# One-hot and key-comparison operands moved into PSUM, exact second-pass window widths, and re-paced list compaction in the two-layer RGCN kernel

A Trainium2 kernel in Tile, reviewed for correctness before it was run.

## The reference

~~~python
import numpy as np
import jax
import jax.numpy as jnp
def _softmax(x, axis=-1):
    return jax.nn.softmax(x, axis=axis)
def _gelu(x):
    return jax.nn.gelu(x, approximate=True)
def _silu(x):
    return jax.nn.silu(x)
def _sigmoid(x):
    return jax.nn.sigmoid(x)
def _layernorm(x, axis=-1, eps=1e-05):
    m = jnp.mean(x, axis=axis, keepdims=True)
    v = jnp.var(x, axis=axis, keepdims=True)
    return (x - m) / jnp.sqrt(v + eps)
def _scatter_add(tgt, idx, src, axis=0):
    return tgt.at[idx].add(src)
def _segment_sum(src, seg, n):
    return jax.ops.segment_sum(src, seg, n)
kernel_name = 'mk_gnn_resnorm_d1_gnn_r8_82d4e1'
def setup_inputs(seed: int=0):
    np.random.seed(seed)
    _w = jnp.asarray
    def _rec_inputs():
        import jax
        import jax.numpy as jnp
        _gk = jax.random.key(seed)
        x = -0.000202 + 1 * jax.random.normal(jax.random.fold_in(_gk, 1), (12500, 128), jnp.float32)
        src = jax.random.randint(jax.random.fold_in(_gk, 2), (200000,), 0, 12500, jnp.int32)
        dst = jax.random.randint(jax.random.fold_in(_gk, 3), (200000,), 0, 12500, jnp.int32)
        _o = jnp.argsort(dst, stable=True)
        src = src[_o]
        dst = dst[_o]
        edge_attr_42 = 0.000171677 + 1.0001 * jax.random.normal(jax.random.fold_in(_gk, 11), (200000, 42), jnp.float32)
        edge_weight = jax.random.uniform(jax.random.fold_in(_gk, 13), (200000,), jnp.float32, 0.0, 0.999998)
        node_vec = jax.random.uniform(jax.random.fold_in(_gk, 14), (12500,), jnp.float32, 0.0, 0.999994)
        return (x, src, dst, edge_attr_42, edge_weight, node_vec)
    x, src, dst, edge_attr_42, edge_weight, node_vec = _rec_inputs()
    def _L0_gnn_setup():
        import jax, jax.numpy as jnp
        import numpy as np
        NODE_EMB_DIM = 16
        NUM_REL = 10
        def _rgcn_layer(x, src, dst, edge_type, w_rel, root, bias):
            N = x.shape[0]
            seg = dst * NUM_REL + edge_type
            xs = x[src]
            sums = jax.ops.segment_sum(xs, seg, num_segments=N * NUM_REL)
            cnt = jax.ops.segment_sum(jnp.ones(seg.shape, x.dtype), seg, num_segments=N * NUM_REL)
            mean = (sums / jnp.maximum(cnt, 1.0)[:, None]).reshape(N, NUM_REL, -1)
            return jnp.einsum('nrd,rdo->no', mean, w_rel) + x @ root + bias
        key = jax.random.key(seed)
        ks = jax.random.split(key, 10)
        N, E, C = (6250, 100000, 128)
        s = 1.0 / np.sqrt(C).astype(np.float32)
        x = jax.random.normal(ks[0], (N, C), jnp.float32)
        last_update = jax.random.uniform(ks[1], (N,), jnp.float32)
        t = jax.random.uniform(ks[2], (E,), jnp.float32)
        msg = jax.random.normal(ks[3], (E, 2 * NODE_EMB_DIM + NUM_REL), jnp.float32)
        w_rel1 = jax.random.normal(ks[4], (NUM_REL, C, C), jnp.float32) * s
        root1 = jax.random.normal(ks[5], (C, C), jnp.float32) * s
        b1 = jnp.zeros((C,), jnp.float32)
        w_rel2 = jax.random.normal(ks[6], (NUM_REL, C, C), jnp.float32) * s
        root2 = jax.random.normal(ks[7], (C, C), jnp.float32) * s
        b2 = jnp.zeros((C,), jnp.float32)
        edge_index = jax.random.randint(ks[8], (2, E), 0, N, dtype=jnp.int32)
        return dict(x=x, last_update=last_update, t=t, msg=msg, w_rel1=w_rel1, root1=root1, b1=b1, w_rel2=w_rel2, root2=root2, b2=b2, edge_index=edge_index)
    _L0_gnn_all = _L0_gnn_setup()
    _L0_gnn_in = {k: v for k, v in _L0_gnn_all.items() if k in ('w_rel1', 'root1', 'b1', 'w_rel2', 'root2', 'b2')}
    del _L0_gnn_all
    return {'x': x, 'src': src, 'dst': dst, 'edge_attr_42': edge_attr_42, 'edge_weight': edge_weight, 'node_vec': node_vec, 'L0_gnn_w_rel1': _L0_gnn_in['w_rel1'], 'L0_gnn_root1': _L0_gnn_in['root1'], 'L0_gnn_b1': _L0_gnn_in['b1'], 'L0_gnn_w_rel2': _L0_gnn_in['w_rel2'], 'L0_gnn_root2': _L0_gnn_in['root2'], 'L0_gnn_b2': _L0_gnn_in['b2']}
def reference(x, src, dst, edge_attr_42, edge_weight, node_vec, L0_gnn_w_rel1, L0_gnn_root1, L0_gnn_b1, L0_gnn_w_rel2, L0_gnn_root2, L0_gnn_b2):
    import jax
    import jax.numpy as jnp
    def _L0_gnn_ref(x, last_update, t, msg, w_rel1, root1, b1, w_rel2, root2, b2, edge_index):
        import jax, jax.numpy as jnp
        import numpy as np
        NODE_EMB_DIM = 16
        NUM_REL = 10
        def _rgcn_layer(x, src, dst, edge_type, w_rel, root, bias):
            N = x.shape[0]
            seg = dst * NUM_REL + edge_type
            xs = x[src]
            sums = jax.ops.segment_sum(xs, seg, num_segments=N * NUM_REL)
            cnt = jax.ops.segment_sum(jnp.ones(seg.shape, x.dtype), seg, num_segments=N * NUM_REL)
            mean = (sums / jnp.maximum(cnt, 1.0)[:, None]).reshape(N, NUM_REL, -1)
            return jnp.einsum('nrd,rdo->no', mean, w_rel) + x @ root + bias
        src, dst = (edge_index[0], edge_index[1])
        edge_type = jnp.argmax(msg[:, NODE_EMB_DIM:-NODE_EMB_DIM], axis=1).astype(jnp.int32)
        h = jax.nn.relu(_rgcn_layer(x, src, dst, edge_type, w_rel1, root1, b1))
        return _rgcn_layer(h, src, dst, edge_type, w_rel2, root2, b2)
    edge_index = jnp.stack([src, dst])
    x = _layernorm(x + _L0_gnn_ref(x, node_vec, edge_weight, edge_attr_42, L0_gnn_w_rel1, L0_gnn_root1, L0_gnn_b1, L0_gnn_w_rel2, L0_gnn_root2, L0_gnn_b2, edge_index), axis=-1)
    return x
_drawn_inputs = setup_inputs
def setup_inputs(seed=0):
    import zlib
    import numpy as np
    out = dict(_drawn_inputs(seed))
    spreads = {'L0_gnn_b1': (0.0, 0.1), 'L0_gnn_b2': (0.0, 0.386)}
    factors = {}
    for name, (base, spread) in spreads.items():
        noise = np.random.default_rng([zlib.crc32(name.encode()), seed]).standard_normal(out[name].shape)
        drawn = base * np.exp(spread * noise) if base else spread * noise
        out[name] = jnp.asarray(drawn.astype(out[name].dtype))
    for name, factor in factors.items():
        out[name] = (out[name] * factor).astype(out[name].dtype)
    return out
~~~

## The kernel before

This version passed the check below.

Parts that the change does not touch are left out, as marked.

~~~python
from contextlib import ExitStack
import concourse.bass as bass
import concourse.tile as tile
from concourse import bass_isa, mybir
from concourse.bass import ds
from concourse.masks import make_identity
from concourse._compat import with_exitstack
F32 = mybir.dt.float32
BF16 = mybir.dt.bfloat16
I32 = mybir.dt.int32
AF = mybir.ActivationFunctionType
ALU = mybir.AluOpType
AX = mybir.AxisListType
PSUM = bass.MemoryType.PSUM
DRAM = bass.MemoryType.DRAM
DVE = mybir.EngineType.DVE
SP = mybir.EngineType.SP
P = 128
NREL = 10
EMB = 16
RS = 32
WN = 12
KW = NREL * WN
WIDE = (17, 25, 33, 40, 48)
WZ = WIDE[-1]
SPREAD = 64
G = 16
QB = 4
GB = 6
OB = 6
GQ = 8
AHEAD = 2
BEHIND = 2
LAND = 2
DB = 8
Q = 32
L = 40
CT = 128
YB = 512
RN = 2 * YB
RW = RN + WZ
RT = 11
KSEEN = (1, 17)
READY = 5
LOW = 1 << 13
OFF = 80
W = 128
GT = 125
EPS = 1e-5
FAR = 1 << 20
@with_exitstack
def rgcn_resnorm_kernel(ctx: ExitStack, tc: tile.TileContext, x, src, dst, attr, w_rel1, root1, b1,
                        w_rel2, root2, b2, out):
    nc = tc.nc
    N, C = x.shape
    E = src.shape[0]
    D = attr.shape[1]
    CE = CT * P
    NT = -(-E // P)
    NCH = -(-NT // CT)
    parts = [(t, min(QB, NT - t)) for t in range(0, NT, QB)]
    NPT = len(parts)
    CP = CT // QB
    NPAD = N + W
    starts = list(range(0, N - YB - 2 * P, YB))
    starts += list(range(starts[-1] + YB, N, P))
    NBLK = len(starts)
# ... lines 68 to 75 left out
    HALF = NT * P - E
    STEP = P * N // E
# ... lines 78 to 84 left out
    NR = (NT - QB * (finished_in(K0) + READY)) // RT
    T0 = NT - RT * NR
    ER = RT * P
    assert NR <= P and T0 <= 2 * CT and ER < 2048 and 2048 * LOW <= 1 << 24
    epochs = []
    for k in range(K0, K1 + 1):
        r = max(0, -(-(QB * (finished_in(k) + READY) - T0) // RT))
        assert r < NR and (not epochs or epochs[-1][1] < r)
        epochs.append((k, r))
    rows_of = [(k, r, (epochs + [(0, NR)])[i + 1][1]) for i, (k, r) in enumerate(epochs)]
    first_seen = {k: T0 + RT * r for k, r in epochs}
    def table_of(t):
        e = max(i for i, (_, r) in enumerate(epochs) if T0 + RT * r <= t)
        return e % 2
    room, groups, slots = {}, [], 0
    for k, a, b in rows_of:
        f = starts[k + 1] / N
        cap = min(ER, int(ER * (1 - f) + 5 * (ER * f * (1 - f)) ** 0.5) + 1)
        cuts = [(a, b, cap)] if b < NR else [(a, b - 1, cap), (b - 1, b, cap)]
        for a, b, cap in cuts:
            if b == NR:
                cap += -(slots + cap) % P
            groups.append((a, b, cap, slots))
            for r in range(a, b):
                room[r] = (slots, cap)
                slots += cap
    assert slots % P == 0 and all(cap <= ER for _, _, cap, _ in groups)
    NT2 = slots // P
    row_of_slot = [r for r in range(NR) for _ in range(room[r][1])]
    def floor_of(t):
        return starts[sum(done_after(k) <= t for k in range(NBLK - 1))]
    def bounds(t):
        return max(0, t * STEP - OFF, floor_of(t)), min(N - 1, t * STEP + OFF)
    def bounds2(u):
        a, b = row_of_slot[u * P], row_of_slot[u * P + P - 1]
        return STEP * (T0 + RT * a) - OFF, min(N - 1, STEP * (T0 + RT * (b + 1)) + OFF)
    def width2(u):
        r = row_of_slot[u * P + P - 1]
        f = 1 - starts[max(k for k, a in epochs if a <= r) + 1] / N
        return min(w for w in WIDE if w >= 11.6 / f + 1)
    const = ctx.enter_context(tc.tile_pool(name="const", bufs=1))
    dram = ctx.enter_context(tc.tile_pool(name="dram", bufs=1, space=DRAM))
    fin = ctx.enter_context(tc.tile_pool(name="fin", bufs=1))
    small = ctx.enter_context(tc.tile_pool(name="small", bufs=2))
    ps_f = ctx.enter_context(tc.tile_pool(name="ps_f", bufs=2, space=PSUM))
    hD = dram.tile([N, C], F32, name="hD")
    hT = dram.tile([C, N], F32, name="hT")
    XH = [dram.tile([N, 2 * C], F32, name=f"XH{i}") for i in range(2)]
    T2 = dram.tile([C, N], F32, name="T2")
    KD = dram.tile([1, L + NT * P + L], F32, name="KD")
    CN = dram.tile([1, NT * P], F32, name="CN")
    LA = dram.tile([1, NT2 * P], F32, name="LA")
    LK = dram.tile([1, NT2 * P], F32, name="LK")
    counts = dram.tile([RS, NPAD], F32, name="counts")
    fast = ctx.enter_context(ExitStack())
    keep = fast.enter_context(tc.tile_pool(name="keep", bufs=1))
    rows_ = fast.enter_context(tc.tile_pool(name="rows", bufs=2))
    gpool = fast.enter_context(tc.tile_pool(name="gpool", bufs=GB))
    dpool = fast.enter_context(tc.tile_pool(name="dpool", bufs=OB))
    first_layer = ExitStack()
    ps_z = first_layer.enter_context(tc.tile_pool(name="ps_z", bufs=5, space=PSUM))
    ps_c = first_layer.enter_context(tc.tile_pool(name="ps_c", bufs=1, space=PSUM))
    prep = first_layer.enter_context(tc.tile_pool(name="prep", bufs=1))
    eqp = first_layer.enter_context(tc.tile_pool(name="eqp", bufs=2))
    ident = const.tile([P, P], F32, name="ident")
    make_identity(nc, ident)
    idxE = keep.tile([P, NT], I32, name="idxE")
    keyE = keep.tile([P, NT], F32, name="keyE")
    wE = keep.tile([P, NT], F32, name="wE")
    seenE = keep.tile([P, NT - T0], F32, name="seenE")
    cc = keep.tile([P, 2, NREL, RW], F32, name="cc")
# ... lines 156 to 167 left out
    def early(c, ins):
        if c < 1:
            tc.keep_in_program_order(ins)
            if first_index:
                tc.add_manual_dep(ins.ins, first_index.ins.name, behind, reason="the first gather waits for it")
        return ins
    def later(ins):
        for f in ahead:
            tc.add_manual_dep(ins.ins, f.ins.name, behind, reason="the first counts wait for it")
    def turned(t, c, shift=0):
# ... lines 178 to 180 left out
        pt = ps_f.tile([P, YB], F32, name="pf")
# ... lines 182 to 186 left out
    def sources_in(c):
        p = chunk_rows(c)
        s_i = prep.tile([P, P], I32, name="s_i")
        rows_from(s_i, src, c, 0, P)
        return s_i
    def sources_turned(c, s_i):
        p = chunk_rows(c)
        s_f = prep.tile([P, P], F32, name="s_f")
# ... lines 195 to 200 left out
    columns = const.tile([P, W], F32, name="columns")
    nc.gpsimd.iota(columns, pattern=[[1, W]], base=0, channel_multiplier=0,
                   allow_small_or_imprecise_dtypes=True)
    iota = columns
    pads = const.tile([P, L + 1], I32, name="pads")
    nc.gpsimd.iota(pads, pattern=[[1, L + 1]], base=FAR, channel_multiplier=0)
    lane = const.tile([P, P], F32, name="lane")
    nc.gpsimd.iota(lane, pattern=[[1, P]], base=0, channel_multiplier=P,
                   allow_small_or_imprecise_dtypes=True)
    even = keep.tile([NCH, CT], F32, name="even")
    nc.gpsimd.iota(even, pattern=[[STEP, CT]], base=0, channel_multiplier=STEP * CT,
                   allow_small_or_imprecise_dtypes=True)
    wide = keep.tile([P, NREL, WZ], F32, name="wide")
    nc.gpsimd.iota(wide, pattern=[[SPREAD, NREL], [1, WZ]], base=0, channel_multiplier=0,
                   allow_small_or_imprecise_dtypes=True)
    place = const.tile([P, 1], F32, name="place")
    nc.gpsimd.iota(place, pattern=[[0, 1]], base=0, channel_multiplier=1, allow_small_or_imprecise_dtypes=True)
    low = const.tile([P, 1], F32, name="low")
    nc.gpsimd.iota(low, pattern=[[0, 1]], base=16 * (STEP * T0 - OFF), channel_multiplier=16 * STEP * RT,
                   allow_small_or_imprecise_dtypes=True)
    riota = const.tile([P, NREL], F32, name="riota")
    nc.vector.tensor_scalar(riota, iota[:, :NREL], -1.0, float(NREL), op0=ALU.mult, op1=ALU.add)
    identb = const.tile([P, P], BF16, name="identb")
    nc.vector.tensor_copy(identb, ident)
    eps = const.tile([P, 1], F32, name="eps")
    nc.vector.memset(eps, EPS)
    own = const.tile([P, P], F32, name="own")
    first = float(chunk_rows(NCH - 1) * P) - 0.5
    nc.vector.tensor_scalar(own, lane, first + HALF, None, op0=ALU.is_gt)
    nc.vector.tensor_scalar(lane, lane, first, None, op0=ALU.is_lt)
    nc.vector.tensor_tensor(own, own, lane, op=ALU.add)
    fl = const.tile([P, 1], F32, name="fl")
    nc.vector.memset(fl, 0.0)
    negs = const.tile([1, HALF], F32, name="negs")
# ... lines 235 to 237 left out
    flag_i = const.tile([1, 1], I32, name="flag_i")
    b_i = keep.tile([NCH, CT], I32, name="b_i")
# ... lines 240 to 244 left out
    def places():
        off = keep.tile([NCH, CT], F32, name="off")
        early(0, nc.vector.tensor_tensor(off, b_i, even, op=ALU.subtract))
        b_f = keep.tile([NCH, CT], F32, name="b_f")
        lows = keep.tile([NCH, CT], F32, name="lows")
        early(0, nc.vector.memset(lows, 0.0))
        for size in (YB, P):
            for k in range(NBLK - 1):
                if done_after(k) < NT and starts[k + 1] - starts[k] == size:
                    early(0, nc.vector.scalar_tensor_tensor(lows, even, STEP * done_after(k) - 0.5, lows,
                                                            op0=ALU.is_gt, op1=ALU.add))
            if size == YB:
                early(0, nc.vector.tensor_scalar(lows, lows, float(YB // P), None, op0=ALU.mult))
# ... lines 258 to 267 left out
        worst = keep.tile([NCH, 1], F32, name="worst")
        nc.vector.tensor_reduce(worst, off, axis=AX.X, op=ALU.max)
        nc.vector.tensor_tensor(fl[:NCH], fl[:NCH], worst, op=ALU.max)
    seen_below = keep.tile([P, 1], F32, name="seen_below")
    rooms = keep.tile([P, 1], F32, name="rooms")
    def row_limits():
# ... lines 274 to 276 left out
        some = keep.tile([P, 1], F32, name="some")
# ... lines 278 to 286 left out
    def weights_in():
        for l, (wr, ro, bi) in enumerate(((w_rel1, root1, b1), (w_rel2, root2, b2))):
            t = const.tile([P, NREL, C], F32, name=f"w{l}")
            later(nc.sync.dma_start(t, wr.rearrange("r d o -> d r o")))
            wsb.append(t)
            t = const.tile([P, C], F32, name=f"root{l}")
            later(nc.sync.dma_start(t, ro))
            rsb.append(t)
            t = const.tile([P, 1], F32, name=f"b{l}")
            later(nc.sync.dma_start(t, bi.rearrange("(c o) -> c o", o=1)))
            bsb.append(t)
    def argmax(c, ty, v, p, n, pool, ri, top):
        early(c, nc.vector.tensor_reduce(top[:p], v, axis=AX.X, op=ALU.max))
        eq = pool.tile([P, n, NREL], F32, name="eq")
        nc.vector.tensor_tensor(eq[:p], v, top[:p, :, None].to_broadcast([p, n, NREL]), op=ALU.is_equal)
        nc.vector.tensor_tensor(eq[:p], eq[:p], ri[:p, None, :].to_broadcast([p, n, NREL]), op=ALU.mult)
        nc.vector.tensor_reduce(top[:p], eq[:p], axis=AX.X, op=ALU.max)
        nc.vector.tensor_scalar(ty, top[:p], -1.0, float(NREL), op0=ALU.mult, op1=ALU.add)
    def attributes_in(c, q):
        p = chunk_rows(c)
        n = p - 1 if c == NCH - 1 else p
        m = prep.tile([P, Q * D], F32, name=f"m{q % 2}")
# ... lines 309 to 314 left out
    def types_in(c):
        p = chunk_rows(c)
        last = c == NCH - 1
        d_i = prep.tile([P, P + L + 1], I32, name="d_i")
# ... lines 319 to 325 left out
        return d_i, prep.tile([P, P], F32, name="ty"), [attributes_in(c, q) for q in range(2)]
    def types_part(c, got, q):
        p = chunk_rows(c)
        argmax(c, got[1][:p, q * Q:(q + 1) * Q], got[2][q][:p].rearrange("p (j d) -> p j d", d=D)[:, :, EMB:EMB + NREL],
               p, Q, prep, riota, prep.tile([P, Q], F32, name="top"))
        if q + 2 < P // Q:
            got[2].append(attributes_in(c, q + 2))
    def types_out(c, got):
# ... lines 334 to 337 left out
        d_f = prep.tile([P, P + L + 1], F32, name="d_f")
        early(c, nc.vector.tensor_copy(d_f[:p], d_i[:p]))
        k = prep.tile([P, P], F32, name="k")
        nc.vector.scalar_tensor_tensor(k[:p], d_f[:p, :P], 16.0, ty[:p], op0=ALU.mult, op1=ALU.add)
        o = L + c * CE
        nc.sync.dma_start(KD[0, o:o + n * P].rearrange("(p e) -> p e", e=P), k[:n])
# ... lines 344 to 346 left out
    def keys_turned(c, got, d_f):
        p = chunk_rows(c)
        key = prep.tile([P, P], F32, name="key")
        nc.vector.tensor_scalar(key[:p], d_f[:p, :P], d_f[:p, 0:1], None, op0=ALU.subtract)
        nc.vector.scalar_tensor_tensor(key[:p], got[1][:p], float(WN), key[:p], op0=ALU.mult, op1=ALU.add)
        return turned(key, c)
    def checked(c, d_f):
        p = chunk_rows(c)
        bad = prep.tile([P, P], F32, name="bad")
        far = prep.tile([P, P], F32, name="far")
        nc.vector.tensor_tensor(bad[:p], d_f[:p, 1:P + 1], d_f[:p, :P], op=ALU.is_lt)
        nc.vector.tensor_tensor(far[:p], d_f[:p, L + 1:], d_f[:p, :P], op=ALU.is_equal)
        nc.vector.tensor_tensor(bad[:p], bad[:p], far[:p], op=ALU.max)
        f = prep.tile([P, 2], F32, name="f")
        nc.vector.tensor_reduce(f[:p, 0:1], bad[:p], axis=AX.X, op=ALU.max)
        nc.vector.tensor_tensor(f[:p, 1:2], d_f[:p, P - 1:P], d_f[:p, 0:1], op=ALU.subtract)
        nc.vector.tensor_scalar(f[:p, 1:2], f[:p, 1:2], float(WN) - 0.5, None, op0=ALU.is_gt)
        nc.vector.tensor_reduce(f[:p, 0:1], f[:p], axis=AX.X, op=ALU.max)
        nc.vector.tensor_tensor(fl[:p], fl[:p], f[:p, 0:1], op=ALU.max)
    def window_of(c):
        t0 = max(0, c * CT - 1)
        p = min(NT, (c + 1) * CT - 1) - t0 if c < NCH - 1 else NT - t0
        return t0, p, p - 1 if c == NCH - 1 else p
    def keys_in(c):
        t0, p, n = window_of(c)
        kh = prep.tile([P, P + 2 * L], F32, name="kh")
        d = nc.sync.dma_start(kh[:n], bass.AP(KD.tensor, KD.offset + t0 * P, [[P, n], [1, P + 2 * L]]))
        if c == 0:
            ahead.append(d)
        if n < p:
            nc.sync.dma_start(kh[n:p], bass.AP(KD.tensor, KD.offset + E - P, [[P, 1], [1, P + 2 * L]]))
        return kh
    def same(c, kh, d):
        p = window_of(c)[1]
        R = P + L
        eq = eqp.tile([P, DB, R], BF16, name="eqb")
        fore = bass.AP(kh.tensor, kh.offset + d, [[kh.ap[0][0], p], [1, DB], [1, R]])
        nc.vector.tensor_tensor(eq[:p], kh[:p, None, :R].to_broadcast([p, DB, R]), fore, op=ALU.is_equal)
        return eq
    def summed_up(c, eq, d, pc):
        p = window_of(c)[1]
        R = P + L
        if d == 1:
            pc = ps_c.tile([P, 4, P], F32, name="pc")
        for k in range(0, DB, 4):
            nc.tensor.matmul(pc[:p], identb[:p, :p], eq[:p, k:k + 4, L:], start=(d + k == 1), stop=False)
            back = bass.AP(eq.tensor, eq.offset + k * R + L - d - k, [[eq.ap[0][0], p], [R - 1, 4], [1, P]])
            nc.tensor.matmul(pc[:p], identb[:p, :p], back, start=False, stop=(d + k + 3 == L))
        return pc
    def weights_turned(c, pc):
        t0, p, n = window_of(c)
        cn = prep.tile([P, P], F32, name="cn")
        wp = prep.tile([P, P], F32, name="wp")
        nc.vector.tensor_reduce(cn[:p], pc[:p].rearrange("p k e -> p e k"), axis=AX.X, op=ALU.add)
        nc.vector.tensor_scalar(cn[:p], cn[:p], 1.0, None, op0=ALU.add)
        nc.vector.reciprocal(wp[:p], cn[:p])
        if c == NCH - 1:
            nc.vector.tensor_tensor(wp[:p], wp[:p], own[:p], op=ALU.mult)
        nc.sync.dma_start(CN[0, t0 * P:(t0 + n) * P].rearrange("(p e) -> p e", e=P), cn[:n])
        if n < p:
            nc.sync.dma_start(CN[:, E - P + HALF:E], cn[n:p, HALF:])
        return turned(wp, c, 1)
    def weights_out(c, at):
        to_edges(wE, at, c)
        _, t0, p = at
        for k, r, s in rows_of:
            a, b = max(t0, T0 + RT * r), min(t0 + p, T0 + RT * s)
            if a < b:
                nc.vector.scalar_tensor_tensor(seenE[:, a - T0:b - T0], idxE[:, a:b], float(starts[k + 1]) - 0.5,
                                               wE[:, a:b], op0=ALU.is_lt, op1=ALU.mult)
    def prepared(c):
        got = types_in(c)
        s_i = sources_in(c + 1) if c + 1 < NCH else None
        yield 2
        if s_i is not None:
            at = sources_turned(c + 1, s_i)
        types_part(c, got, 0)
# ... lines 424 to 465 left out
    zero = const.tile([P, YB], F32, name="zero")
    def rows_in(k):
        last = "e" if k == NBLK - 1 else ""
        xb = fin.tile([P, len(block(k)[2]) if last else 4, C], F32, name="xb" + last)
        rows_dma(xb, x, k, False)
        return xb
    def features_in(k, l, xb):
        n0, n, subs = block(k)
        last = "e" if k == NBLK - 1 else ""
        fT = fin.tile([P, (len(subs) if last else 4) * P], F32, name="fT" + last)
# ... lines 476 to 478 left out
        pt = ps_f.tile([P, YB], F32, name="pf")
# ... lines 480 to 483 left out
    def summed(fT, k, l):
        n0, n, subs = block(k)
        po = ps_f.tile([P, YB], F32, name="pf")
# ... lines 487 to 489 left out
    def shifted(po, k, l):
        n = block(k)[1]
        a = fin.tile([P, YB], F32, name="a")
        nc.scalar.activation(a[:, :n], po[:, :n], AF.Identity if l else AF.Relu, bias=bsb[l])
        return a
    def block_rows(a, k, l):
        n0, n, subs = block(k)
        pr = ps_f.tile([P, 4, C], F32, name="pf")
        for t, h in subs:
            nc.tensor.transpose(pr[:h, t, :], a[:, t * P:t * P + h], ident)
        if not l:
            nc.sync.dma_start(hT[:, n0:n0 + n], a[:, :n])
            hb = fin.tile([P, 4, C], F32, name="hb")
# ... lines 503 to 509 left out
    def normed(k, xb, pr):
        v = fin.tile([P, 4, C], F32, name="v")
        mv = small.tile([P, 4, 2], F32, name="mv")
        rstd = small.tile([P, 4], F32, name="rstd")
# ... lines 514 to 516 left out
        for t, h in subs:
            st = small.tile([P, nc.vector.BN_STATS_DIM], F32, name="st")
# ... lines 519 to 523 left out
        o = fin.tile([P, 4, C], F32, name="o")
# ... lines 525 to 528 left out
    HELD = "clamped to a node on the chip"
    def cleared(l, k, h):
        n0, n, _ = block(k)
        o = n0 % RN
        H = NREL // 2
# ... lines 534 to 541 left out
    def projected(k, l, last, po=None, more=True):
        n0, n, _ = block(k)
        o = n0 % RN
        if po is None:
            po = ps_f.tile([P, YB], F32, name="pf")
# ... lines 547 to 559 left out
    def ones(keys, cols, n, w):
        oh = dpool.tile([P, YB], F32, name="oh")
# ... lines 562 to 588 left out
    class Later:
# ... lines 590 to 593 left out
        def run(self, t):
            while True:
# ... lines 596 to 598 left out
                for d in now:
                    self.due.remove(d)
                    d[1](t)
        def job(self, t, g, unit):
            def step(t):
                wait = next(g, None)
                if wait is not None:
                    self.at(t + wait * unit, step)
            self.at(t, step)
    ALL, ONE, TWO = slice(0, 2), slice(0, 1), slice(1, 2)
    END = 1 << 30
# ... lines 610 to 618 left out
    def layer_1():
# ... lines 620 to 624 left out
        def finish(k, t):
# ... lines 626 to 635 left out
            def rows_out(_):
                pr = ps_f.tile([P, 4, C], F32, name="pf")
# ... lines 638 to 640 left out
                hb = fin.tile([P, 4, C], F32, name="hb")
# ... lines 642 to 650 left out
            def second(_):
                n0, n, _ = block(k)
                po = projected(k, 1, (rsb[1], a), more=both)
                t2 = fin.tile([P, YB], F32, name="v")
# ... lines 655 to 657 left out
            if reused:
                todo.at(t + u, lambda t: cleared(0, k, 0))
                todo.at(t + 2 * u, lambda t: cleared(0, k, 1))
            todo.at(t + 3 * u, second)
            if both:
                todo.at(t + 4 * u, lambda t: cleared(1, k, 0))
# ... lines 664 to 673 left out
        fTs[0] = features_in(0, 0, xbs[0])
        jobs = Later()
        for c in range(1, NCH):
            jobs.job(max(0, (c - 1) * CP - 3) * QB, prepared(c), QB)
        for b in range(2):
            for i, a in enumerate(range(0, N, 2 * YB)):
                jobs.at((1 + (i + b * 13) * 2) * QB, lambda t, b=b, a=a: table_rows(b, a))
        for i, a in enumerate(range(0, NREL * RW, YB)):
            def wipe(t, a=a):
                m = min(YB, NREL * RW - a)
                nc.scalar.activation(cc[:, 1].rearrange("p r n -> p (r n)")[:, a:a + m], zero[:, :m], AF.Copy)
            jobs.at((2 + i) * QB, wipe)
        for p in range(-AHEAD, NPT + BEHIND):
            if p + AHEAD < NPT:
                t0, n = parts[p + AHEAD]
                ohs[p + AHEAD] = ones(keyE[:, t0:t0 + n], columns, n, WN)
            if p < 0:
                continue
            t = p * QB
            if p < NPT:
                t0, n = parts[p]
                g = gpool.tile([P, GQ * C], F32, name="g")
                oh = ohs.pop(p)
                zps[p] = []
                for j in range(n):
# ... lines 699 to 709 left out
                for j in range(n):
                    i = t0 + j
                    if j % 2 == 0:
                        zps[p].append(ps_z.tile([P, YB], F32, name="zp"))
                    zp, a = zps[p][-1], j % 2 * 2 * KW
                    for l in range(2 if i >= T0 else 1):
                        nc.tensor.matmul(zp[:, a + l * KW:a + (l + 1) * KW], g[:, (2 * j + l) * C:(2 * j + l + 1) * C],
                                         oh[:, j * KW:(j + 1) * KW], start=True, stop=True)
            if p == NPT - CP // 4:
                xbs[NBLK - 1] = rows_in(NBLK - 1)
                fTs[NBLK - 1] = features_in(NBLK - 1, 0, xbs[NBLK - 1])
            jobs.run(t)
            q = p - BEHIND
            if q >= 0:
                t0, n = parts[q]
                if t0 % CT == 0:
                    row = rows_.tile([1, CT], I32, name="row")
# ... lines 727 to 748 left out
    for a in range(0, NREL * RW, YB):
        m = min(NREL * RW - a, YB)
        nc.scalar.activation(flat[:, a:a + m], zero[:, :m], AF.Copy)
    got = types_in(0)
    for q in range(P // Q):
        types_part(0, got, q)
    d_f = types_out(0, got)
    kh = keys_in(0)
    to_edges(keyE, keys_turned(0, got, d_f), 0)
    checked(0, d_f)
    pc = None
    for d in range(1, L + 1, DB):
        pc = summed_up(0, same(0, kh, d), d, pc)
    weights_out(0, weights_turned(0, pc))
    places()
    row_limits()
# ... lines 765 to 768 left out
    comp = fast.enter_context(tc.tile_pool(name="comp", bufs=1))
    ps_m = fast.enter_context(tc.tile_pool(name="ps_m", bufs=1, space=PSUM))
    ps_y = fast.enter_context(tc.tile_pool(name="ps_y", bufs=3, space=PSUM))
    idxB = comp.tile([P, NT2], I32, name="idxB")
    keyB = comp.tile([P, NT2], F32, name="keyB")
    wB = comp.tile([P, NT2], F32, name="wB")
    rowB = comp.tile([1, NT2], I32, name="rowB")
    def brought_together():
        PADS = 1024
        spans_ = {}
        at = 0
        for name, m in (("A", ER), ("X", PADS + ER), ("Y", PADS + ER), ("K", ER), ("S", ER), ("V", ER)):
            spans_[name] = flat[:NR, at:at + m]
            at += m
        assert at <= NREL * RW
        A, X, Y, K, S, V = (spans_[n] for n in "AXYKSV")
        Si = S.bitcast(I32)
        real = E - (NT - RT) * P
        nc.vector.memset(Si[:, real:], -1)
        for to, a, o in ((Si, src, 0), (A, CN, 0), (K, KD, L)):
            whole = NR - 1 if to is Si else NR
            nc.sync.dma_start(to[:whole], bass.AP(a.tensor, a.offset + o + T0 * P, [[ER, whole], [1, ER]]))
            if whole < NR:
                nc.sync.dma_start(to[whole:NR, :real], bass.AP(a.tensor, a.offset + o + (NT - RT) * P, [[ER, 1], [1, real]]))
        nc.scalar.activation(X[:, :YB], zero[:NR], AF.Copy)
        nc.scalar.activation(X[:, YB:PADS], zero[:NR], AF.Copy)
        nc.scalar.activation(Y[:, :YB], zero[:NR], AF.Copy)
        nc.scalar.activation(Y[:, YB:PADS], zero[:NR], AF.Copy)
        nc.vector.tensor_scalar(V, Si, seen_below[:NR], None, op0=ALU.is_ge)
        nc.vector.scalar_tensor_tensor(A, Si, 128.0, A, op0=ALU.mult, op1=ALU.add)
        nc.vector.tensor_scalar(X[:, PADS:], V, -1.0, 1.0, op0=ALU.mult, op1=ALU.add)
        f = comp.tile([P, 2], F32, name="fB")
        nc.vector.tensor_reduce(f[:NR, 0:1], V, axis=AX.X, op=ALU.add)
        nc.vector.tensor_tensor(f[:NR, 1:2], f[:NR, 0:1], rooms[:NR], op=ALU.is_gt)
        nc.vector.tensor_tensor(fl[:NR], fl[:NR], f[:NR, 1:2], op=ALU.max)
        nc.vector.tensor_scalar(K, K, low[:NR], 0.0, op0=ALU.subtract, op1=ALU.max)
        yield 0
        a, b = X, Y
        for s in range(11):
            m = 1 << s
            nc.vector.tensor_tensor(b[:, PADS:], a[:, PADS:], a[:, PADS - m:PADS + ER - m], op=ALU.add)
            a, b = b, a
            if s % 2:
                yield 1 if s > 6 else 0
        nc.vector.scalar_tensor_tensor(b[:, PADS:], a[:, PADS:], float(LOW), K, op0=ALU.mult, op1=ALU.add)
        d0, d1 = a[:, PADS:].bitcast(I32), b[:, PADS:].bitcast(I32)
        nc.vector.tensor_tensor(d0, b[:, PADS:], V, op=ALU.mult)
        yield 1
        for s in range(11):
            m = 1 << s
            go = ps_m.tile([P, 3 * YB], I32, name="go")[:NR, :ER]
            nc.vector.tensor_scalar(go, d0, LOW << s, None, op0=ALU.bitwise_and)
            nc.vector.scalar_tensor_tensor(d1, go, 0.5, d0, op0=ALU.is_lt, op1=ALU.mult)
            yield 1
            nc.vector.copy_predicated(d1[:, :ER - m], go[:, m:], d0[:, m:])
            nc.vector.copy_predicated(A[:, :ER - m], go[:, m:], A[:, m:])
            d0, d1 = d1, d0
            yield 1
        nc.gpsimd.iota(S, pattern=[[1, ER]], base=0, channel_multiplier=0, allow_small_or_imprecise_dtypes=True)
        nc.vector.tensor_scalar(d0, d0, LOW - 1, None, op0=ALU.bitwise_and)
        nc.vector.scalar_tensor_tensor(A, S, f[:NR, 0:1], A, op0=ALU.is_lt, op1=ALU.mult)
        yield 1
        for r, s, cap, to in groups:
            nc.sync.dma_start(LA[0, to:to + (s - r) * cap].rearrange("(r e) -> r e", e=cap), A[r:s, :cap])
        nc.vector.tensor_scalar(V, S, f[:NR, 0:1], float(LOW - 1), op0=ALU.is_ge, op1=ALU.mult)
        nc.vector.tensor_tensor(V, V, d0, op=ALU.max)
        nc.vector.tensor_scalar(V, V, low[:NR], None, op0=ALU.add)
        for r, s, cap, to in groups:
            nc.sync.dma_start(LK[0, to:to + (s - r) * cap].rearrange("(r e) -> r e", e=cap), V[r:s, :cap])
        yield 1
        for c in range(-(-NT2 // P)):
            yield from listed(c)
    def listed(c):
        u0 = c * P
        p = min(P, NT2 - u0)
        la = comp.tile([P, P], F32, name="la")
        lk = comp.tile([P, P], F32, name="lk")
        for to, a in ((la, LA), (lk, LK)):
            nc.sync.dma_start(to[:p], bass.AP(a.tensor, a.offset + u0 * P, [[P, p], [1, P]]))
        yield 1
        li = comp.tile([P, P], I32, name="li")
        s_f = comp.tile([P, P], F32, name="bs_f")
        nc.vector.tensor_copy(li[:p], la[:p])
        si = comp.tile([P, P], I32, name="si")
        nc.vector.tensor_scalar(si[:p], li[:p], 7, None, op0=ALU.arith_shift_right)
        nc.vector.tensor_copy(s_f[:p], si[:p])
        ps = ps_f.tile([P, YB], F32, name="pf")
        nc.tensor.transpose(ps[:, :p], s_f[:p], ident[:p, :p])
        ki = comp.tile([P, P], I32, name="ki")
        dn = comp.tile([P, P], F32, name="dn")
        nc.vector.tensor_copy(ki[:p], lk[:p])
        nc.vector.tensor_scalar(si[:p], ki[:p], 4, None, op0=ALU.arith_shift_right)
        b = comp.tile([P, 4], F32, name="bB")
        bi = comp.tile([P, 1], I32, name="biB")
        nc.vector.tensor_reduce(b[:p, 0:1], si[:p], axis=AX.X, op=ALU.min)
        nc.vector.tensor_copy(bi[:p], b[:p, 0:1])
        nc.vector.tensor_scalar(bi[:p], bi[:p], RN - 1, None, op0=ALU.bitwise_and)
# ... lines 866 to 868 left out
        key = comp.tile([P, P], F32, name="keyb")
        nc.vector.scalar_tensor_tensor(key[:p], ki[:p], float(SPREAD), dn[:p], op0=ALU.mult, op1=ALU.add)
        yield 1
        nc.vector.tensor_copy(idxB[:, u0:u0 + p], ps[:, :p])
        pk = ps_f.tile([P, YB], F32, name="pf")
        nc.tensor.transpose(pk[:, :p], key[:p], ident[:p, :p])
        v = comp.tile([P, P], F32, name="vB")
# ... lines 876 to 887 left out
        w = comp.tile([P, P], F32, name="wb")
# ... lines 889 to 893 left out
        pw = ps_f.tile([P, YB], F32, name="pf")
# ... lines 895 to 898 left out
    def flagged():
        pf = ps_f.tile([P, YB], F32, name="pf")
        nc.tensor.transpose(pf[0:1, :P], fl, ident)
        flag_f = const.tile([1, 1], F32, name="flag_f")
        nc.vector.tensor_reduce(flag_f, pf[0:1, :P], axis=AX.X, op=ALU.max)
        nc.vector.tensor_copy(flag_i, flag_f)
    def layer_2():
# ... lines 906 to 933 left out
        def fetched(k):
            if k < NBLK and k not in xbs:
# ... lines 936 to 938 left out
                fTs[k] = fin.tile([P, (len(subs) if last else 4) * P], F32, name="fT" + last)
                nc.sync.dma_start(fTs[k][:, :n], T2[:, n0:n0 + n])
        def finish(k, i):
            todo.run(END)
            fetched(k)
            u = 4 if i < len(order) else 0
            folded(TWO, k, WZ)
            n = block(k)[1]
            po = projected(k, 1, (ident, fTs[k]))
            a = fin.tile([P, YB], F32, name="a")
            nc.scalar.activation(a[:, :n], po[:, :n], AF.Copy)
            def turn(_):
                pr = ps_f.tile([P, 4, C], F32, name="pf")
# ... lines 952 to 962 left out
        fetched(0)
        flag = None
        gs, ohs, zps, offs = {}, {}, {}, {}
        AH, BE = 3, 2
        i = 0
        jobs.job(0, brought_together(), QB)
        NB = len(bunches)
        made = 0
        for p in range(-AH, NB + BE):
            if p + AH < NB:
                second, t0, n, w = bunches[p + AH]
                keys = keyB if second else keyE
                ohs[p + AH] = ones(keys[:, t0:t0 + n], wide if second else columns, n, w)
            if p == -AH:
                jobs.run(0)
            if p < 0:
                continue
            if p < NB:
                second, t0, n, w = bunches[p]
                oh = ohs.pop(p)
                zp = zps[p] = ps_y.tile([P, YB], F32, name="zp")
                for j in range(n):
                    if made % GQ == 0:
                        g = gpool.tile([P, GQ * C], F32, name="g")
                    gs[p, j] = g, made % GQ
                    made += 1
                    idx = (idxB if second else idxE)[:, t0 + j:t0 + j + 1]
                    gathered(g, gs[p, j][1], hD, idx, 1)
                for j in range(n):
                    scaled(*gs[p, j], (wB if second else wE)[:, t0 + j:t0 + j + 1])
                m = NREL * w
                for j in range(n):
# ... lines 995 to 997 left out
                i += n
            if flag is None and i >= len(order) - 8 * QB:
                flagged()
                fetched(NBLK - 1)
            if flag is None and i >= len(order) - 2 * QB:
                flag = 0
            jobs.run(i)
            q = p - BE
            if q >= 0:
                second, t0, n, w = bunches[q]
                for j in range(n):
                    t = t0 + j
                    if (second, t) not in offs:
                        m = min(G, NT2 - t if second else T0 - t)
                        if second:
                            m = min(m, G)
                            vals = offsets(rowB[:, t:t + m], t, m, bounds2)
                        else:
                            if t % CT == 0:
                                row = rows_.tile([1, CT], I32, name="row")
                                nc.scalar.dma_start(row, b_i[t // CT:t // CT + 1, :])
                            vals = offsets(row[:, t % CT:t % CT + m], t, m, bounds)
                        offs = {(second, t + d): v for d, v in enumerate(vals)}
                    sum_into(TWO, zps[q], j * NREL * w, offs[second, t], w)
                del zps[q]
                passed = sum(b[2] for b in bunches[:q + 1])
                while done < NBLK and passed >= done_at(done):
                    finish(done, i + (p if p >= NB else 0))
                    done += 1
            todo.run(i)
        todo.run(END)
        assert not jobs.due and done == NBLK
        return nc.values_load_multi_w_load_instructions(
            flag_i[0:1, 0:1], min_val=0, max_val=1, skip_runtime_bounds_check_because=HELD)[1][0]
    with tc.manual_schedule():
        flag = layer_2()
    fast.close()
    gp = ctx.enter_context(tc.tile_pool(name="gp", bufs=2))
    ga = ctx.enter_context(tc.tile_pool(name="ga", bufs=1))
    gps = ctx.enter_context(tc.tile_pool(name="gps", bufs=1, space=PSUM))
    acc = ga.tile([P, NPAD], F32, name="acc")
# ... lines 1039 to 1041 left out
    def relations(ty, dt):
        o = gp.tile([P, RS], dt, name="rel" + ("b" if dt == BF16 else "f"))
        nc.vector.tensor_scalar(o, iota[:, :RS], ty, None, op0=ALU.is_equal)
        return o
    def each_tile(before, stages):
        with tc.For_i(0, E, GT) as e:
            d_i = gp.tile([P, 1], I32, name="gd_i")
            nc.sync.dma_start(d_i[:GT], dst[ds(e, GT)].rearrange("(e o) -> e o", o=1))
            a = gp.tile([P, 1, D], F32, name="ga")
            nc.sync.dma_start(a[:GT, 0], attr[ds(e, GT), :])
            ty = gp.tile([P, 1], F32, name="gty")
            nc.vector.memset(ty, 0.0)
            argmax(2, ty[:GT], a[:GT, :, EMB:EMB + NREL], GT, 1, gp, riota,
                   gp.tile([P, 1], F32, name="gtop"))
            d = gp.tile([P, 1], F32, name="gd")
            mx = gp.tile([P, 2], F32, name="gmx")
# ... lines 1058 to 1062 left out
            gm = gp.tile([P, 2], F32, name="gm")
            nc.gpsimd.partition_all_reduce(gm, mx, P, bass_isa.ReduceOp.max)
            base = gp.tile([P, 1], F32, name="gbase")
            nc.vector.tensor_scalar(base, gm[:, 1:2], -1.0, 0.0, op0=ALU.mult, op1=ALU.max)
            nc.vector.tensor_scalar(base, base, float(N - 1), None, op0=ALU.min)
            bw = gp.tile([P, 2], I32, name="gbw")
            nc.vector.tensor_copy(bw[:, 0:1], base)
            nc.vector.tensor_tensor(d, d, base, op=ALU.subtract)
            span = gp.tile([P, 1], F32, name="gspan")
# ... lines 1072 to 1080 left out
            for body, after in stages:
                dw = gp.tile([P, 1], F32, name="gdw")
# ... lines 1083 to 1088 left out
    def g_count(d, rel, off):
        oh = gp.tile([P, W], BF16, name="gohb")
        nc.vector.tensor_scalar(oh, iota, d, None, op0=ALU.is_equal)
        pc = gps.tile([P, W], F32, name="gpc")
        nc.tensor.matmul(pc[:RS], rel, oh, start=True, stop=True)
        nc.vector.tensor_tensor(acc[:RS, ds(off, W)], acc[:RS, ds(off, W)], pc[:RS], op=ALU.add)
    def g_before(table):
        def before(e, ty):
            rel = relations(ty, F32)
            pt = gps.tile([P, P], F32, name="gpt")
            nc.tensor.transpose(pt[:RS], rel, ident)
            relT = gp.tile([RS, P], F32, name="grelT")
            nc.scalar.activation(relT, pt[:RS], AF.Copy)
            v = gp.tile([P, 1], F32, name="gv")
            nc.vector.memset(v, 0.0)
            s_i = gp.tile([P, 1], I32, name="gs_i")
            nc.sync.dma_start(s_i[:GT], src[ds(e, GT)].rearrange("(e o) -> e o", o=1))
            g = gp.tile([P, C], F32, name="gg")
# ... lines 1107 to 1111 left out
    def g_look(d, st, off):
        relT, v = st[:2]
        cw = gp.tile([RS, W], F32, name="gcw")
        nc.sync.dma_start(cw, counts[:, ds(off, W)])
        pl = gps.tile([P, W], F32, name="gpl")
        nc.tensor.matmul(pl, relT, cw, start=True, stop=True)
        junk = gp.tile([P, W], F32, name="gjunk")
        part = gp.tile([P, 1], F32, name="gpart")
        nc.vector.scalar_tensor_tensor(junk, iota, d, pl, op0=ALU.is_equal, op1=ALU.mult, accum_out=part)
        nc.vector.tensor_tensor(v, v, part, op=ALU.add)
    def g_messages(l):
        def messages(st):
# ... lines 1124 to 1126 left out
            pm = gps.tile([P, C], F32, name="gpm")
            for r in range(NREL):
                vr = gp.tile([P, 1], F32, name="gvr")
                nc.vector.tensor_scalar(vr, ty, float(r), v, op0=ALU.is_equal, op1=ALU.mult)
                gr = gp.tile([P, C], F32, name="ggr")
                nc.vector.tensor_scalar(gr, g, vr, None, op0=ALU.mult)
                pt = gps.tile([P, P], F32, name="gpt")
                nc.tensor.transpose(pt, gr, ident)
                gT = gp.tile([P, P], F32, name="ggT")
                nc.scalar.activation(gT, pt, AF.Copy)
                nc.tensor.matmul(pm, gT, wsb[l][:, r, :], start=(r == 0), stop=(r == NREL - 1))
            ms = gp.tile([P, C], F32, name="gms")
# ... lines 1139 to 1141 left out
    def g_add(d, ms, off):
        oh = gp.tile([P, W], F32, name="gohf")
        nc.vector.tensor_scalar(oh, iota, d, None, op0=ALU.is_equal)
        pc = gps.tile([P, W], F32, name="gpc")
# ... lines 1146 to 1159 left out
_INS = ["x", "src", "dst", "edge_attr_42", "L0_gnn_w_rel1", "L0_gnn_root1", "L0_gnn_b1", "L0_gnn_w_rel2",
        "L0_gnn_root2", "L0_gnn_b2"]
def kernel(**inputs):
# ... lines 1163 to 1169 left out
    for name in _INS:
        a = _np.ascontiguousarray(inputs[name])
        arrays[f"in_{name}_dram"] = a
        args.append(nc.dram_tensor(f"in_{name}_dram", a.shape, _mybir.dt.from_np(a.dtype), kind="ExternalInput").ap())
    shape = _np.shape(inputs["x"])
    args.append(nc.dram_tensor("out_0_dram", shape, _mybir.dt.float32, kind="ExternalOutput").ap())
# ... lines 1176 to 1180 left out
~~~

## The change

The change gives the hot VectorE comparisons one PSUM operand instead of two SBUF operands, so that they stop competing with GpSimd for the shared SBUF port. Iota tables, argmax scratch and the chunk's keys live in one PSUM bank during layer 1. In layer 2 the tables share the three banks of the compaction mask. Window widths of compacted tiles become the smallest integer that fits instead of one of five steps, and padding keys are held inside the node range of their row. The compaction job starts later and is spread more evenly, and the flag is reduced once.

~~~diff
--- before.py
+++ after.py
@@ -20,10 +20,9 @@
 EMB = 16
 RS = 32
 WN = 12
 KW = NREL * WN
-WIDE = (17, 25, 33, 40, 48)
-WZ = WIDE[-1]
+WZ = 48
 SPREAD = 64
 G = 16
 QB = 4
 GB = 6
@@ -120,9 +119,11 @@
         return STEP * (T0 + RT * a) - OFF, min(N - 1, STEP * (T0 + RT * (b + 1)) + OFF)
     def width2(u):
         r = row_of_slot[u * P + P - 1]
         f = 1 - starts[max(k for k, a in epochs if a <= r) + 1] / N
-        return min(w for w in WIDE if w >= 11.6 / f + 1)
+        w = int(11.6 / f + 1.99)
+        assert w <= WZ
+        return w
     const = ctx.enter_context(tc.tile_pool(name="const", bufs=1))
     dram = ctx.enter_context(tc.tile_pool(name="dram", bufs=1, space=DRAM))
     fin = ctx.enter_context(tc.tile_pool(name="fin", bufs=1))
     small = ctx.enter_context(tc.tile_pool(name="small", bufs=2))
@@ -219,8 +220,17 @@
     nc.gpsimd.iota(low, pattern=[[0, 1]], base=16 * (STEP * T0 - OFF), channel_multiplier=16 * STEP * RT,
                    allow_small_or_imprecise_dtypes=True)
     riota = const.tile([P, NREL], F32, name="riota")
     nc.vector.tensor_scalar(riota, iota[:, :NREL], -1.0, float(NREL), op0=ALU.mult, op1=ALU.add)
+    bank = ps_c.tile([P, YB], F32, name="bank")
+    at = [0]
+    def in_bank(n):
+        at[0] += n
+        assert at[0] <= YB
+        return bank[:, at[0] - n:at[0]]
+    iotaP, riotaP, topP, kpP = in_bank(KW), in_bank(NREL), [in_bank(Q), in_bank(Q)], in_bank(P + 2 * L)
+    nc.vector.tensor_copy(iotaP, columns[:, :KW])
+    nc.vector.tensor_copy(riotaP, riota)
     identb = const.tile([P, P], BF16, name="identb")
     nc.vector.tensor_copy(identb, ident)
     eps = const.tile([P, 1], F32, name="eps")
     nc.vector.memset(eps, EPS)
@@ -326,9 +336,9 @@
         return d_i, prep.tile([P, P], F32, name="ty"), [attributes_in(c, q) for q in range(2)]
     def types_part(c, got, q):
         p = chunk_rows(c)
         argmax(c, got[1][:p, q * Q:(q + 1) * Q], got[2][q][:p].rearrange("p (j d) -> p j d", d=D)[:, :, EMB:EMB + NREL],
-               p, Q, prep, riota, prep.tile([P, Q], F32, name="top"))
+               p, Q, prep, riotaP, topP[q % 2])
         if q + 2 < P // Q:
             got[2].append(attributes_in(c, q + 2))
     def types_out(c, got):
         p = chunk_rows(c)
@@ -378,17 +388,19 @@
         return kh
     def same(c, kh, d):
         p = window_of(c)[1]
         R = P + L
+        if d == 1:
+            nc.vector.tensor_copy(kpP[:p], kh[:p])
         eq = eqp.tile([P, DB, R], BF16, name="eqb")
         fore = bass.AP(kh.tensor, kh.offset + d, [[kh.ap[0][0], p], [1, DB], [1, R]])
-        nc.vector.tensor_tensor(eq[:p], kh[:p, None, :R].to_broadcast([p, DB, R]), fore, op=ALU.is_equal)
+        nc.vector.tensor_tensor(eq[:p], kpP[:p, None, :R].to_broadcast([p, DB, R]), fore, op=ALU.is_equal)
         return eq
     def summed_up(c, eq, d, pc):
         p = window_of(c)[1]
         R = P + L
         if d == 1:
-            pc = ps_c.tile([P, 4, P], F32, name="pc")
+            pc = ps_f.tile([P, 4, P], F32, name="pf")
         for k in range(0, DB, 4):
             nc.tensor.matmul(pc[:p], identb[:p, :p], eq[:p, k:k + 4, L:], start=(d + k == 1), stop=False)
             back = bass.AP(eq.tensor, eq.offset + k * R + L - d - k, [[eq.ap[0][0], p], [R - 1, 4], [1, P]])
             nc.tensor.matmul(pc[:p], identb[:p, :p], back, start=False, stop=(d + k + 3 == L))
@@ -685,9 +697,9 @@
             jobs.at((2 + i) * QB, wipe)
         for p in range(-AHEAD, NPT + BEHIND):
             if p + AHEAD < NPT:
                 t0, n = parts[p + AHEAD]
-                ohs[p + AHEAD] = ones(keyE[:, t0:t0 + n], columns, n, WN)
+                ohs[p + AHEAD] = ones(keyE[:, t0:t0 + n], iotaP, n, WN)
             if p < 0:
                 continue
             t = p * QB
             if p < NPT:
@@ -772,8 +784,12 @@
     idxB = comp.tile([P, NT2], I32, name="idxB")
     keyB = comp.tile([P, NT2], F32, name="keyB")
     wB = comp.tile([P, NT2], F32, name="wB")
     rowB = comp.tile([1, NT2], I32, name="rowB")
+    mask = ps_m.tile([P, 3 * YB], I32, name="go")
+    iotaM = mask[:, ER:ER + KW].bitcast(F32)
+    nc.vector.tensor_copy(iotaM, columns[:, :KW])
+    tables = {WN: iotaM}
     def brought_together():
         PADS = 1024
         spans_ = {}
         at = 0
@@ -801,23 +817,23 @@
         nc.vector.tensor_reduce(f[:NR, 0:1], V, axis=AX.X, op=ALU.add)
         nc.vector.tensor_tensor(f[:NR, 1:2], f[:NR, 0:1], rooms[:NR], op=ALU.is_gt)
         nc.vector.tensor_tensor(fl[:NR], fl[:NR], f[:NR, 1:2], op=ALU.max)
         nc.vector.tensor_scalar(K, K, low[:NR], 0.0, op0=ALU.subtract, op1=ALU.max)
-        yield 0
+        yield 1
         a, b = X, Y
         for s in range(11):
             m = 1 << s
             nc.vector.tensor_tensor(b[:, PADS:], a[:, PADS:], a[:, PADS - m:PADS + ER - m], op=ALU.add)
             a, b = b, a
-            if s % 2:
-                yield 1 if s > 6 else 0
+            if s % 3 == 2:
+                yield 1
         nc.vector.scalar_tensor_tensor(b[:, PADS:], a[:, PADS:], float(LOW), K, op0=ALU.mult, op1=ALU.add)
         d0, d1 = a[:, PADS:].bitcast(I32), b[:, PADS:].bitcast(I32)
         nc.vector.tensor_tensor(d0, b[:, PADS:], V, op=ALU.mult)
         yield 1
         for s in range(11):
             m = 1 << s
-            go = ps_m.tile([P, 3 * YB], I32, name="go")[:NR, :ER]
+            go = mask[:NR, :ER]
             nc.vector.tensor_scalar(go, d0, LOW << s, None, op0=ALU.bitwise_and)
             nc.vector.scalar_tensor_tensor(d1, go, 0.5, d0, op0=ALU.is_lt, op1=ALU.mult)
             yield 1
             nc.vector.copy_predicated(d1[:, :ER - m], go[:, m:], d0[:, m:])
@@ -829,14 +845,18 @@
         nc.vector.scalar_tensor_tensor(A, S, f[:NR, 0:1], A, op0=ALU.is_lt, op1=ALU.mult)
         yield 1
         for r, s, cap, to in groups:
             nc.sync.dma_start(LA[0, to:to + (s - r) * cap].rearrange("(r e) -> r e", e=cap), A[r:s, :cap])
-        nc.vector.tensor_scalar(V, S, f[:NR, 0:1], float(LOW - 1), op0=ALU.is_ge, op1=ALU.mult)
+        top = float(16 * (STEP * RT + 2 * OFF) + 15)
+        nc.vector.tensor_scalar(V, S, f[:NR, 0:1], top, op0=ALU.is_ge, op1=ALU.mult)
         nc.vector.tensor_tensor(V, V, d0, op=ALU.max)
-        nc.vector.tensor_scalar(V, V, low[:NR], None, op0=ALU.add)
+        nc.vector.tensor_scalar(V, V, top, low[:NR], op0=ALU.min, op1=ALU.add)
         for r, s, cap, to in groups:
             nc.sync.dma_start(LK[0, to:to + (s - r) * cap].rearrange("(r e) -> r e", e=cap), V[r:s, :cap])
         yield 1
+        widest = mask[:, :NREL * WZ].bitcast(F32).rearrange("p (r n) -> p r n", n=WZ)
+        nc.vector.tensor_copy(widest, wide)
+        tables[WZ] = widest
         for c in range(-(-NT2 // P)):
             yield from listed(c)
     def listed(c):
         u0 = c * P
@@ -964,16 +984,16 @@
         flag = None
         gs, ohs, zps, offs = {}, {}, {}, {}
         AH, BE = 3, 2
         i = 0
-        jobs.job(0, brought_together(), QB)
+        jobs.job(3 * QB, brought_together(), QB)
         NB = len(bunches)
         made = 0
         for p in range(-AH, NB + BE):
             if p + AH < NB:
                 second, t0, n, w = bunches[p + AH]
                 keys = keyB if second else keyE
-                ohs[p + AH] = ones(keys[:, t0:t0 + n], wide if second else columns, n, w)
+                ohs[p + AH] = ones(keys[:, t0:t0 + n], tables[WZ if second else WN], n, w)
             if p == -AH:
                 jobs.run(0)
             if p < 0:
                 continue
@@ -998,9 +1018,8 @@
                 i += n
             if flag is None and i >= len(order) - 8 * QB:
                 flagged()
                 fetched(NBLK - 1)
-            if flag is None and i >= len(order) - 2 * QB:
                 flag = 0
             jobs.run(i)
             q = p - BE
             if q >= 0:
~~~

## The check

The check is the build for the chip, then a run in the instruction-level simulator with its race detector on. The run must end, and the outputs must be finite and agree with the reference within bounds. The ways it can end:

A. it passes
B. a data race: two accesses to the same memory (SBUF, PSUM or DRAM) that nothing orders, a PSUM bank conflict among them
C. a semaphore race: a wait that different increments can meet, or an increment or clear that is not ordered with a wait and can change what the wait sees
D. deadlock or hang: instructions wait on each other for ever, whether the build finds the cycle, the simulator stops, or the run times out
E. NaN or inf turns up in an output or on the way
F. wrong values: finite, but they differ from the reference by more than the check allows
G. a read of memory that was never written or still holds another tile's data, or an access out of bounds
H. the build refuses the kernel: no space, an operand or instruction that the hardware rules do not allow, or a check of the builder such as low-precision accumulation
I. the chip stops the program with an error

## The review, before the run

**PSUM space.** Layer 1 uses `ps_f` 2, `ps_z` 5 and `ps_c` 1, which is 8 banks. `pc` leaves `ps_c`, and `bank` takes its place. Layer 2 uses `ps_f` 2, `ps_m` 3 and `ps_y` 3, again 8. `in_bank` hands out 120+10+32+32+208 = 402 of 512 words. In `mask`, `iotaM` takes words 1408..1527 of 1536, past `go`'s `:ER` = 1408.

**PSUM operands.** The Trainium skill's PSUM page allows one PSUM tensor input per VectorE instruction.
- `argmax` pairs `v` with `top`, then `eq` with `ri`: one PSUM input each.
- `same` pairs `kpP` with `fore`, which is in SBUF.
- `ones` pairs keys in SBUF with a table in PSUM.
- All PSUM writes by VectorE here are 4-byte. Every visible access to `bank` and `mask` is on VectorE, so no second engine meets those banks. The body of `ones` is not shown; it must run on VectorE and pick its view by `w` or shape rather than by tile identity.

**Slots of `pf`: least trusted.** `pc` now occupies one of two `pf` slots from `summed_up` at `d == 1` through five steps (1, 9, 17, 25, 33) until `weights_turned` reduces it. Other `pf` users run meanwhile.
- `features_in`, `rows_out` and `second` appear to write and drain their tile within one step, so they can take turns on the other slot.
- Chunk 0 shows `to_edges(keyE, ...)` before the first `summed_up`. `weights_turned` reads `pc` before `turned` takes its tile.
- A deadlock needs a second tile held across a step while `pc` is open. Slots come from a free pool, so a long-held tile does not block the other slot. The hidden part of `prepared` leaves some doubt.

**Accumulation in `pc`.** `start` occurs only at `d + k == 1`. The other `pf` tile is another bank, so its transposes cannot clear `pc`'s bits.

**Shared mask.** `go` is rewritten over `[:NR, :ER]` on each of 11 trips before it is read. `widest` overwrites words 0..479 after the last trip, on the same engine. `iotaM` is disjoint from both. The old per-trip tile had one buffer anyway.

**Job timing.** The job starts at 12. One yield, three scan yields and the combine yield reach 32. Twenty-two mask yields reach 120, and two more reach 128, where `tables[WZ]` is set and `listed(0)` begins. `NR <= P` forces T0 ≥ 1563 − 1408 = 155. With first-layer tiles in fours, `ones` for second tiles runs about 12 tiles before T0; with K0 = 1, T0 is probably near 180. `listed(0)` should have written `keyB` near 140. Later lists gain a lead.

**Widths.** `int(11.6 / f + 1.99)` is about the ceiling of the old requirement. The smallest is 14, distinct from WN. At block 17, f = 0.263 gives 46 ≤ 48. Overflow needs 127 or fewer edges over a span expecting about 186, roughly 2e-6 per tile. An overflow should only raise the fallback flag. Three, two or one tiles still fit in 512 words.

**Padding.** `top` = 16·248+15 = 3983 < 8191 and keeps type 15, so the key is at least 960 and matches nothing in `wide` (maximum 623). Its node equals the upper limit in `bounds2` before the cap at N−1. Real keys inside the checked offsets are not clipped. An immediate followed by a pointer scalar already appears in `g_messages`.

**Reads and flag.** `kpP[:p]` copies all 208 columns; the old shifted view already read to column 208, so they were written. `flagged()` now runs once, 32 tiles from the end, long after the last `listed` updates `fl`.

**Numerics.** Moves are fp32 to fp32, so the comparisons are unchanged.

A 74%, B 3%, C 1%, D 9%, E 1%, F 4%, G 3%, H 4%, I 1%.

Forecast: A.

## The result

The version passed the check.

## An earlier try

An earlier version of this change deadlocked:

~~~text
DeadlockException: Deadlock detected!
Tile go_21958 (needed by I-21959, InstTensorCopy from kernel.py::857) is waiting for a slot of tag 'go' (without tag= or offset=, a tile's tag is its name) of pool 'ps_m' (bufs=1); all of that tag's slots are held by go_20645.
Tile zp_21970 (needed by I-21988, InstMatmult from kernel.py::1016) is waiting for a slot of tag 'zp' (without tag= or offset=, a tile's tag is its name) of pool 'ps_y' (bufs=3); all of that tag's slots are held by zp_21807, zp_21837, zp_21937.
Tile la_22194 (needed by I-22196, InstDMACopy from kernel.py::867) is waiting for a slot of tag 'la' (without tag= or offset=, a tile's tag is its name) of pool 'comp' (bufs=1); all of that tag's slots are held by la_21960.
If the tiles on a line above must be live at the same time, raise bufs= for their tag or give some of them another tag.
  line 1195, in kernel: with _tile.TileContext(nc) as tc:
~~~

From that version to this one:

~~~diff
--- before.py
+++ after.py
@@ -847,19 +847,19 @@
         for r, s, cap, to in groups:
             nc.sync.dma_start(LA[0, to:to + (s - r) * cap].rearrange("(r e) -> r e", e=cap), A[r:s, :cap])
         top = float(16 * (STEP * RT + 2 * OFF) + 15)
         nc.vector.tensor_scalar(V, S, f[:NR, 0:1], top, op0=ALU.is_ge, op1=ALU.mult)
         nc.vector.tensor_tensor(V, V, d0, op=ALU.max)
         nc.vector.tensor_scalar(V, V, top, low[:NR], op0=ALU.min, op1=ALU.add)
         for r, s, cap, to in groups:
             nc.sync.dma_start(LK[0, to:to + (s - r) * cap].rearrange("(r e) -> r e", e=cap), V[r:s, :cap])
         yield 1
-        widest = ps_m.tile([P, 3 * YB], F32, name="go")[:, :NREL * WZ].rearrange("p (r n) -> p r n", n=WZ)
+        widest = mask[:, :NREL * WZ].bitcast(F32).rearrange("p (r n) -> p r n", n=WZ)
         nc.vector.tensor_copy(widest, wide)
         tables[WZ] = widest
         for c in range(-(-NT2 // P)):
             yield from listed(c)
     def listed(c):
         u0 = c * P
         p = min(P, NT2 - u0)
         la = comp.tile([P, P], F32, name="la")
         lk = comp.tile([P, P], F32, name="lk")
~~~

## Which parts matter

Each of these was run through the same check:

- the change without its part at lines 24 to 124 (from `WIDE = (17, 25, 33, 40, 48)`) of the kernel before: passed the check

## Why

**One tile for the mask, the iota and the wide table.** This place is decided by a run. In the earlier try `widest` was a fresh tile, `ps_m.tile([P, 3 * YB], F32, name="go")`, in a pool with `bufs=1`. The holder, `go_20645`, is `mask`: it is first written by `nc.vector.tensor_copy(iotaM, columns[:, :KW])`, before `layer_2` runs. The waiter, `go_21958`, comes later in code order. Its first write is I-21959 at line 857, which by the printed numbering is `nc.vector.tensor_copy(widest, wide)`.

The holder cannot be freed there, because `tables[WN]` is still needed. The job starts at 12 and passes 29 yields of 4 tiles before `widest`, so that copy falls near tile 128. T0 is at least 1563 − 11·128 = 155, and `ones` runs three bunches ahead. `ones` calls on `iotaM` for first-pass tiles past about 140 therefore still follow the copy. If `ones` is VectorE work, those readers queue behind the copy that waits for them.

The other two lines of the message look like consequences. `la_21960` is loaded after the copy, and its VectorE readers stand behind it. The three held `zp` tiles precede the copy, but their `sum_into` calls follow `jobs.run(i)`, where the copy is issued.

The passing version writes `widest = mask[:, :NREL * WZ].bitcast(F32)`. No slot is requested, so what is left to check is which words each user touches and in what order:
- `widest` uses words 0 to 479. The last `go` reads of that area come earlier in the same generator.
- `iotaM` uses words 1408 to 1527. `go` stops at `:ER` = 1408 and `widest` at 480, so the later iota readers keep their table.

Placing `iotaM` inside the first 1408 words would have let the masks overwrite it (not run).

**Timing of `tables[WZ]`.** The entry is set near tile 128, and second-pass `ones` begins about 12 tiles before T0, so after about 143. With a job started much later, the lookup would come before the entry exists (not run).

**`pc` in `ps_f`.** It holds one of two `pf` slots from `d == 1` until `weights_turned` reduces it. The other users must take turns on the second slot. The pass shows that no cycle closed. A second `pf` tile held across a step during that time could have closed a cycle (not run).

**One PSUM input each.** `argmax` pairs SBUF `v` or `eq` with one PSUM operand, and `same` pairs `kpP` with SBUF `fore`. Had `fore` also come from `kpP`, both inputs would lie in PSUM. The Trainium skill's page "PSUM — Partial Sum Buffer" says the second is then read as zeros without an error (not run).

**Widths and padding.** The version without the part at lines 24 to 124 also passed, so the rest stands with the five-step widths. With exact widths, the tile after block 17 gets 46, within `WZ` = 48. Padding keys end in type 15, so they start at 960 and match nothing up to 623.

**Not settled.** The bodies of `ones`, `sum_into`, parts of `prepared` and the list of bunches are left out. The trip counts above rest on the printed yields and on tiles taken in order.

## On a chip

A simulator pass does not show whether the PSUM operands save any time. The reason to expect it is the skill's SBUF page, where a VectorE instruction with two SBUF inputs contends with GpSimd reads. For `bank` and `mask`, the bank-collision rule of the PSUM page is met in the printed code, where every access to them is on VectorE; the body of `ones` is not printed, and nothing shown is a run on a chip.

## The review in hindsight

The forecast was right. The steps that carried it were the bank count of 8 in both layers, one PSUM input per comparison, and the word ranges in the mask: "`iotaM` is disjoint from both". The passing run agrees with all three.

The review put its least trust in the `pf` slots, where its reasoning held. The earlier try shows that a close form of this change failed at another place, the `go` tag with its single slot. The review came near with "The old per-trip tile had one buffer anyway" but went no further. It did not say that the mask tile now has readers after `widest`, through `tables = {WN: iotaM}`. With one slot, that fact rules out a fresh tile of the tag at this point. The review's own figures, the copy at 128, T0 of at least 155 and the lead of about 12 tiles, were enough to show it.

"T0 is probably near 180" was a guess from lines left out. The lower bound of 155 already carried the argument for `tables[WZ]`; for `keyB`, near 140 against about 143, it left little room.

## What to carry to other kernels

When a long-lived table moves into a tile whose tag has one slot, list every later reader of that table in code order before any new tile of the tag is asked for. A new tile whose first write precedes such a reader deadlocked here, while a view of the same tile passed. With a view, check instead that the word ranges are disjoint or that the old readers come first, and which engines touch the shared banks. When VectorE operands move to PSUM, count the PSUM inputs of each instruction, since the Trainium skill allows only one tensor input from there.
